# A change to a kernel

A Trainium2 kernel in raw Bass. Each change is traced through the code before it is run; then its result is given, and at the end why.

## The inputs

The reference program's inputs, by name, type and shape:

~~~text
x: float32 [4, 512, 512]
ctx_512: float32 [4, 512, 128]
mask_SxS2_bk1: bool [512, 512]
mask_BxS2_bf0: bool [4, 512]
g_xattn: float32 [1]
g_ffn: float32 [1]
L0_xattn_Wq: float32 [128, 128]
L0_xattn_bq: float32 [128]
L0_xattn_Wk: float32 [128, 128]
L0_xattn_bk: float32 [128]
L0_ffn_w_gate: float32 [2048, 512]
L0_ffn_w_up: float32 [2048, 512]
L0_ffn_w_down: float32 [512, 2048]
~~~

## The kernel

This version passes the check below. Parts that the changes do not touch are left out, as marked.

~~~python
from contextlib import ExitStack
import numpy as np
import concourse.bass as bass
from concourse import mybir
F32 = mybir.dt.float32
F16 = mybir.dt.float16
BF16 = mybir.dt.bfloat16
U8 = mybir.dt.uint8
ALU = mybir.AluOpType
ACT = mybir.ActivationFunctionType
AX = mybir.AxisListType
P = 128
B, S, D = 4, 512, 512
H = 128
I = 2048
TILES = S // P
T = B * TILES
KD = D // P
KI = I // P
NC = I // 512
CH = KD * 512
NH = 4
WARM = 8
EPS_LN = 1e-5
EPS_Q = 1e-5
QMAX = 127.0
LOW = 1536.0
ROUND = 1.5 * 2.0 ** 23
MAGIC = ROUND + float(0x6600)
MASKED = -1.5e35
NEG = -3.4028234663852886e38
SCALING = float(H) ** -0.5
GROUPS = [(0, 2), (2, 4), (4, 8), (8, 12), (12, 16)]
def group_of(t):
    return t // 2 if t < 4 else t // 4 + 1
def pair(p):
    return 2 * p, 2 * p + 2
def flamingo_block(nc, x, ctxT, attn_mask, pad_mask, gains, wqT, wkT, biases, w_gate, w_up, w_down, out):
    stack = ExitStack()
    with stack:
        def sb(name, shape, dt=F32):
            return stack.enter_context(nc.sbuf_tensor(name, shape, dt))
        def pb(name, shape, dt=F32):
            return stack.enter_context(nc.psum_tensor(name, shape, dt))
        def sem(name):
            return stack.enter_context(nc.semaphore(name))
        stage_a = sb("stage_a", [P, NC, CH])
        stage_b = sb("stage_b", [P, NC, CH])
        gate_w = sb("gate_w", [P, NC, KD, 512], BF16)
        up_w = sb("up_w", [P, NC, KD, 512], BF16)
        down_w = sb("down_w", [P, NC, KD, 512], BF16)
        abs_part = sb("abs_part", [P, 3, NC])
        wscale = sb("wscale", [P, 3])
        winv = sb("winv", [P, 3])
# ... lines 55 to 115 left out
        pD = pb("pD", [P, 512])
        pA = pb("pA", [P, 512])
        pT16 = [p[:, :].bitcast(F16).rearrange("p (k t) -> p k t", t=P) for p in pT]
        pA16 = pA[:, :].bitcast(F16).rearrange("p (k t) -> p k t", t=P)
        first_banks = [pA, pT[0], pT[1], pU[0]]
        x23 = stage_b[:, 0:2, :].rearrange("p n (j d) -> p (n j) d", d=D)
        def xt(t):
            return x01[:, t, :] if t < 2 * TILES else x23[:, t - 2 * TILES, :]
# ... lines 124 to 129 left out
        x_loaded = [sem(f"x_loaded{g}") for g in range(len(GROUPS))]
        w_loaded = [sem(f"w_loaded{n}") for n in range(3 * NC)]
        stored = sem("stored")
        consts = sem("consts")
# ... lines 134 to 139 left out
        wsum_done = sem("wsum_done")
        wsum_read = sem("wsum_read")
        wscale_done = sem("wscale_done")
        winv_done = sem("winv_done")
# ... lines 144 to 152 left out
        q_ready = sem("q_ready")
        k_ready = sem("k_ready")
        stats1_part = sem("stats1_part")
        stats1_done = sem("stats1_done")
# ... lines 157 to 159 left out
        score_done = sem("score_done")
        scored = sem("scored")
        masked = sem("masked")
        negb_ready = sem("negb_ready")
# ... lines 164 to 187 left out
        xT_done = sem("xT_done")
        xqT_ready = sem("xqT_ready")
        gate_done = sem("gate_done")
        up_done = sem("up_done")
# ... lines 192 to 205 left out
        HQ_BY = ["AP" if t < TILES else "VA" if t % TILES == 1 or t == T - 1 else "AA" for t in range(T)]
        def hq_count(who, t, h):
            return "".join(HQ_BY)[:2 * t + h + 1].count(who)
# ... lines 209 to 211 left out
        ABS_BY = ["AAAA", "AVAA", "AAAA"]
        ROUND_BY = ["PPPV", "PVPP", "PPPP"]
        SIGN_BY = ["VAVA", "VVAA", "AAAA"]
        def wait_ternary(engine, m, n):
            if SIGN_BY[m][n] == "A":
                engine.wait_ge(w_ready_act, count(SIGN_BY, "A", m, n))
            else:
                engine.wait_ge(w_ready_dve, count(SIGN_BY, "V", m, n))
        def count(table, who, m, n):
            return "".join(table)[:NC * m + n + 1].count(who)
        block = stack.enter_context(nc.Block())
        @block.sync
        def _(sp):
            def load_x(g):
                t0, t1 = GROUPS[g]
                b, j0, j1 = t0 // TILES, t0 % TILES, (t1 - 1) % TILES + 1
                if b >= 2:
                    wait_ternary(sp, 1, b - 2)
                dst = x01[:, t0:t1, :] if b < 2 else x23[:, t0 - 2 * TILES:t1 - 2 * TILES, :]
                src = x[b, j0 * P:j1 * P, :].rearrange("(j p) d -> p j d", p=P)
                sp.dma_start(dst, src).then_inc(x_loaded[g], 16)
            def load_ctx(b):
                if b >= 2:
                    sp.wait_ge(k_done, b - 1)
                sp.dma_start(ctx_s[:, b % 2, :], ctxT[b]).then_inc(ctx_loaded[b], 16)
            def load_w(m, n):
                if m == 2:
                    wait_ternary(sp, 0, n)
                sp.dma_start(stages[m][:, n, :], w_dram[m][n]).then_inc(w_loaded[NC * m + n], 16)
            def store(t):
                sp.wait_ge(final_ready, t + 1)
                b, j = divmod(t, TILES)
                sp.dma_start(out[b, j * P:(j + 1) * P, :], xt(t)).then_inc(stored, 16)
# ... lines 245 to 252 left out
            load_w(0, 3)
            for n in range(NC):
                load_w(1, n)
            load_ctx(1)
            load_x(2)
            for n in range(NC):
                load_w(2, n)
            load_ctx(2)
# ... lines 261 to 267 left out
        def _(pool):
            def pad_mask_bias(b0, b1):
                pool.tensor_scalar(pad_bias[:, b0:b1, :], pad_u8[:, b0 * S:b1 * S].rearrange("p (b t) -> p b t", t=S),
                                   MASKED, 1.0, ALU.mult, ALU.mult).then_inc(bias_made, 1)
            def attn_mask_bias(j0, j1):
                pool.tensor_scalar(attn_bias[:, j0:j1, :], attn_u8[:, j0 * S:j1 * S].rearrange("p (j t) -> p j t", t=S),
                                   MASKED, 1.0, ALU.mult, ALU.mult).then_inc(bias_made, 1)
            def mask(t):
                b, j = divmod(t, TILES)
                if t >= 2:
                    pool.wait_ge(masked, t - 1)
                pool.tensor_tensor(mask_bias[:, t % 2, :], attn_bias[:, j, :], pad_bias[:, b, :], ALU.add)\
                    .then_inc(mask_ready, 1)
            def rstd(g):
                t0, t1 = GROUPS[g]
                pool.wait_ge(stats1_done, t1)
                pool.tensor_scalar(ve1[:, t0:t1], mv1[:, t0:t1, 1], EPS_LN, 1.0, ALU.add, ALU.mult)\
                    .then_inc(ve1_done, 1)
                pool.wait_ge(ve1_done, g + 1)
                pool.tensor_tensor(rstd1[:, t0:t1], ve1[:, t0:t1], halves[:, 1:2].broadcast_to([P, t1 - t0]),
                                   ALU.pow).then_inc(rstd1_ready, 1)
            def residual1(t):
                probs_t = probs[:, t % TILES, :]
                pool.wait_ge(rgate_ready, group_of(t) + 1)
                pool.tensor_scalar(probs_t, probs_t, rgate[:, t:t + 1], 1.0, ALU.mult, ALU.mult).then_inc(gated, 1)
                pool.wait_ge(gated, t - TILES + 1)
                pool.tensor_tensor(xt(t), probs_t, xt(t), ALU.add).then_inc(x2_pool, 1)
            def std2(p):
                t0, t1 = pair(p)
                pool.wait_ge(stats2_done, t1)
                pool.tensor_scalar(ve2[:, t0:t1], mv2[:, t0:t1, 1], EPS_LN, 1.0, ALU.add, ALU.mult)\
                    .then_inc(ve2_done, 1)
                pool.wait_ge(ve2_done, p + 1)
                pool.tensor_tensor(sd2[:, t0:t1], ve2[:, t0:t1], halves[:, 0:1].broadcast_to([P, 2]),
                                   ALU.pow).then_inc(std2_ready, 1)
                pool.tensor_tensor(rs2[:, t0:t1], ve2[:, t0:t1], halves[:, 1:2].broadcast_to([P, 2]),
                                   ALU.pow).then_inc(std2_ready, 1)
            def centre(t):
                pool.wait_ge(stats2_done, t + 1)
                pool.tensor_scalar(probs[:, t % TILES, :], xt(t), mv2[:, t, 0:1], -1.0, ALU.subtract, ALU.mult)\
                    .then_inc(xm_pool, 1)
            def quantise_x(t):
                pool.wait_ge(ninv1_ready, t // 2 + 1)
                pool.wait_ge(xm_pool, t - TILES + 1)
                pool.tensor_scalar(probs[:, t % TILES, :], probs[:, t % TILES, :], ninv1[:, t:t + 1], MAGIC,
                                   ALU.mult, ALU.add).then_inc(xq_pool, 1)
            def gate_scales(p):
                t0, t1 = pair(p)
                pool.wait_ge(den1_done, p + 1)
                pool.wait_ge(std2_ready, 2 * p + 2)
                pool.tensor_tensor(xs[:, t0:t1], den1[:, t0:t1], rs2[:, t0:t1], ALU.mult).then_inc(xs_done, 1)
                if p == 0:
                    pool.wait_ge(ws127_done, 1)
                pool.wait_ge(xs_done, p + 1)
                pool.tensor_scalar(act_g[:, t0:t1], xs[:, t0:t1], ws127[:, 0:1], 1.0, ALU.mult, ALU.mult)\
                    .then_inc(act_g_ready, 1)
            def up_scales(p):
                t0, t1 = pair(p)
                if p == 0:
                    pool.wait_ge(ws127_done, 2)
                pool.tensor_scalar(act_u[:, t0:t1], xs[:, t0:t1], ws127[:, 1:2], 1.0, ALU.mult, ALU.mult)\
                    .then_inc(act_u_done, 1)
                pool.wait_ge(act_u_done, p + 1)
                pool.tensor_scalar(act_e[:, t0:t1], act_u[:, t0:t1], 1.0 / EPS_Q, 1.0, ALU.mult, ALU.mult)\
                    .then_inc(act_e_ready, 1)
            def weight_round(m, n):
                pool.wait_ge(winv_done, m + 1)
                pool.tensor_scalar(stages[m][:, n, :], stages[m][:, n, :], winv[:, m:m + 1], ROUND,
                                   ALU.mult, ALU.add).then_inc(w_round_pool, 1)
            def scale_out(t):
                if t == 0:
                    pool.wait_ge(down_k_done, 1)
                pool.wait_ge(den2_done, t + 1)
                pool.tensor_scalar(out_scale[:, t:t + 1], den2[:, t:t + 1], act_u[:, t:t + 1], down_k[:, :],
                                   ALU.mult, ALU.mult).then_inc(oscale_ready, 1)
            def quantise_hidden(t, h):
                pool.wait_ge(inv2_ready, t + 1)
                part = hid[:, t % NH, h * 1024:(h + 1) * 1024]
                pool.tensor_scalar(part, part, inv2[:, t:t + 1], MAGIC, ALU.mult, ALU.add).then_inc(hq_pool, 1)
            pool.memset(ones[:, :], 1.0).then_inc(consts, 1)
            pool.memset(round_c[:, :], ROUND).then_inc(consts, 1)
            pool.memset(nround_c[:, :], -ROUND).then_inc(consts, 1)
            pool.memset(magic_c[:, :], MAGIC).then_inc(consts, 1)
            pool.memset(halves[:, 0:1], 0.5).then_inc(consts, 1)
            pool.memset(halves[:, 1:2], -0.5).then_inc(consts, 1)
            pool.memset(ident32[:, :], 0.0).then_inc(ident_made, 1)
            pool.wait_ge(ident_made, 1)
            pool.affine_select(out=ident32[:, :], in_=ident32[:, :], compare_op=ALU.not_equal, fill=1.0,
                               base=0, pattern=[[-1, P]], channel_multiplier=1).then_inc(ident_made, 1)
            pool.wait_ge(ident_made, 2)
            pool.tensor_copy(ident[:, :], ident32[:, :]).then_inc(ident_made, 1)
            pool.wait_ge(consts, 6)
            pool.wait_ge(mask_loaded, 32)
            pad_mask_bias(0, 1)
            attn_mask_bias(0, 2)
            rstd(0)
            pool.wait_ge(bias_made, 2)
            mask(0)
            mask(1)
            attn_mask_bias(2, 4)
            pad_mask_bias(1, 4)
            pool.wait_ge(bias_made, 4)
            mask(2)
            mask(3)
            rstd(1)
            std2(0)
            weight_round(0, 0)
            weight_round(0, 1)
            gate_scales(0)
            weight_round(0, 2)
            mask(4)
            mask(5)
            std2(1)
            weight_round(1, 0)
            weight_round(1, 2)
            weight_round(1, 3)
            gate_scales(1)
            up_scales(0)
            up_scales(1)
            rstd(2)
            mask(6)
            for n in range(NC):
                weight_round(2, n)
            mask(7)
            scale_out(0)
            quantise_hidden(0, 1)
            scale_out(1)
            quantise_hidden(1, 1)
            residual1(4)
            residual1(5)
            scale_out(2)
            quantise_hidden(2, 1)
            centre(4)
            centre(5)
            std2(2)
            residual1(6)
            residual1(7)
            quantise_x(4)
            quantise_x(5)
            gate_scales(2)
            up_scales(2)
            centre(6)
            centre(7)
            std2(3)
            scale_out(3)
            quantise_hidden(3, 1)
            quantise_x(6)
            quantise_x(7)
            gate_scales(3)
            up_scales(3)
            rstd(3)
            mask(8)
            mask(9)
            for t in range(TILES, T):
                s, b = t % TILES, t // TILES
                a = TILES * (b + 1)
                p = a // 2
                more = b + 1 < B
                if s == 0 and b >= 2:
                    quantise_x(t + 2)
                    quantise_x(t + 3)
                    gate_scales(t // 2 + 1)
                    up_scales(t // 2 + 1)
                if more:
                    if s == 0:
                        mask(a + 2)
                    if s == 1:
                        mask(a + 3)
                    if s == 2:
                        residual1(a)
                        residual1(a + 1)
                        residual1(a + 2)
                        centre(a)
                        residual1(a + 3)
                        centre(a + 1)
                        std2(p)
                    if s == 3:
                        quantise_x(a)
                        quantise_x(a + 1)
                        gate_scales(p)
                        up_scales(p)
# ... lines 449 to 451 left out
                        if b + 2 < B:
                            rstd(b + 3)
                            mask(a + 4)
                            mask(a + 5)
                scale_out(t)
        @block.scalar
        def _(act):
            def weight_abs(m, n):
                act.wait_ge(w_loaded[NC * m + n], 16)
                act.activation(ternary[m][:, n, :, :].rearrange("p k n -> p (k n)"), stages[m][:, n, :], ACT.Abs,
                               accum_out=abs_part[:, m, n:n + 1]).then_inc(abs_act, 1)
            def weight_sign(m, n):
                if ROUND_BY[m][n] == "P":
                    act.wait_ge(w_round_pool, count(ROUND_BY, "P", m, n))
                else:
                    act.wait_ge(w_round_dve, count(ROUND_BY, "V", m, n))
                act.activation(ternary[m][:, n, :, :].rearrange("p k n -> p (k n)"), stages[m][:, n, :], ACT.Sign,
                               bias=nround_c[:, :]).then_inc(w_ready_act, 1)
            def q_copy(b):
                act.wait_ge(q_done, b + 1)
                if b >= 2:
                    act.wait_ge(score_done, TILES * (b - 1))
                act.activation(qT[:, b % 2, :], pA[:, :], ACT.Identity, scale=SCALING, bias=bqs[:, :])\
                    .then_inc(q_ready, 1)
            def k_copy(b):
                act.wait_ge(k_done, b + 1)
                act.activation(kT[:, b % 2, :], pA[:, :], ACT.Identity, bias=bias_s[:, 1:2]).then_inc(k_ready, 1)
            def exp(t):
                act.wait_ge(negb_ready, group_of(t) + 1)
                act.activation(probs[:, t % TILES, :], probs[:, t % TILES, :], ACT.Exp, scale=rstd1[:, t:t + 1],
                               bias=negb[:, t:t + 1], accum_out=sums[:, t:t + 1]).then_inc(exp_done, 1)
            def centre(t):
                act.wait_ge(stats2_done, t + 1)
                act.activation(probs[:, t % TILES, :], xt(t), ACT.Identity, scale=-1.0,
                               bias=mv2[:, t, 0:1]).then_inc(xm_act, 1)
            def quantise_x(t):
                act.wait_ge(ninv1_ready, t // 2 + 1)
                act.activation(probs[:, t % TILES, :], probs[:, t % TILES, :], ACT.Identity,
                               scale=ninv1[:, t:t + 1], bias=magic_c[:, :]).then_inc(xq_act, 1)
            def silu(t, n):
                c = NC * t + n
                if n == 0:
                    if t % 2 == 0:
                        act.wait_ge(act_g_ready, t // 2 + 1)
                    if t >= NH:
                        act.wait_ge(hidT_done, 2 * (t - NH) + 2)
                    if t == NH - 1:
                        act.wait_ge(bias_made, 4)
                act.wait_ge(gate_done, c + 1)
                act.activation(hid[:, t % NH, n * 512:(n + 1) * 512], pG[n % 2][:, :], ACT.Silu,
                               scale=act_g[:, t:t + 1]).then_inc(silu_done, 1)
            def quantise_hidden(t, h):
                act.wait_ge(inv2_ready, t + 1)
                part = hid[:, t % NH, h * 1024:(h + 1) * 1024]
                act.activation(part, part, ACT.Identity, scale=inv2[:, t:t + 1], bias=magic_c[:, :])\
                    .then_inc(hq_act, 1)
            def copy_hiddenT(t, h):
                act.wait_ge(hidT_done, 2 * t + h + 1)
                if t:
                    act.wait_ge(down_half, 2 * (t - 1) + h + 1)
                act.activation(hidT[:, 8 * h:8 * h + 8, :], pT16[h], ACT.Copy, bias=-LOW).then_inc(hidT_ready, 1)
            act.dma_start(wq_s[:, :], wqT).then_inc(wq_loaded, 16)
            act.dma_start(bias_s[:, :], biases).then_inc(bias_loaded, 16)
            act.dma_start(wk_s[:, :], wkT).then_inc(wk_loaded, 16)
            act.dma_start(tanh_raw[:, :], gains.broadcast_to([P, 2])).then_inc(gains_loaded, 16)
            act.wait_ge(gains_loaded, 16)
            act.activation(tanh_g[:, :], tanh_raw[:, :], ACT.Tanh).then_inc(tanh_done, 1)
            act.wait_ge(bqs_done, 1)
            q_copy(0)
            k_copy(0)
            weight_abs(0, 0)
            weight_abs(0, 1)
            exp(0)
            exp(1)
            weight_abs(0, 2)
            weight_abs(0, 3)
            centre(0)
            centre(1)
            exp(2)
            exp(3)
            act.wait_ge(consts, 6)
            weight_abs(1, 0)
            quantise_x(0)
            quantise_x(1)
            weight_sign(0, 1)
            weight_abs(1, 2)
            weight_abs(1, 3)
            silu(0, 0)
            silu(0, 1)
            weight_sign(0, 3)
            centre(2)
            centre(3)
            silu(0, 2)
            silu(0, 3)
            quantise_x(2)
            quantise_x(3)
            weight_sign(1, 2)
            silu(1, 0)
            silu(1, 1)
            weight_abs(2, 0)
            silu(1, 2)
            silu(1, 3)
            weight_abs(2, 1)
            weight_sign(1, 3)
            q_copy(1)
            weight_abs(2, 2)
            k_copy(1)
            weight_abs(2, 3)
            for n in range(NC):
                silu(2, n)
            quantise_hidden(0, 0)
            for n in range(NC):
                silu(3, n)
                weight_sign(2, n)
            copy_hiddenT(0, 0)
            copy_hiddenT(0, 1)
            quantise_hidden(1, 0)
            copy_hiddenT(1, 0)
            copy_hiddenT(1, 1)
            for t in range(TILES, 2 * TILES):
                exp(t)
            quantise_hidden(2, 0)
            q_copy(2)
            copy_hiddenT(2, 0)
            k_copy(2)
            quantise_hidden(3, 0)
            for t in range(TILES, T):
                s, b = t % TILES, t // TILES
                a = TILES * (b + 1)
                more = b + 1 < B
                silu(t, 0)
                copy_hiddenT(t - 2, 1)
                if s == 3 and b + 2 < B:
                    q_copy(b + 2)
                silu(t, 1)
                if t > TILES and HQ_BY[t - 1][0] == "A":
                    quantise_hidden(t - 1, 0)
                if s == 3 and b + 2 < B:
                    k_copy(b + 2)
                silu(t, 2)
                if t > TILES:
                    quantise_hidden(t - 1, 1)
                silu(t, 3)
                copy_hiddenT(t - 1, 0)
                if s == 1 and more:
                    for j in range(TILES):
                        exp(a + j)
            copy_hiddenT(T - 2, 1)
            quantise_hidden(T - 1, 1)
            for h in range(2):
                copy_hiddenT(T - 1, h)
        @block.tensor
        def _(pe):
            def weight_sum(m):
                pe.wait_ge(abs_act, count(ABS_BY, "A", m, NC - 1))
                if "V" in ABS_BY[m]:
                    pe.wait_ge(abs_dve, count(ABS_BY, "V", m, NC - 1))
                if m:
                    pe.wait_ge(wsum_read, m)
                pe.matmul(pD[:, 0:NC], ones[:, :], abs_part[:, m, :], start=True, stop=True)\
                  .then_inc(wsum_done, 1)
            def project_q(b):
                pe.wait_ge(ctx_loaded[b], 16)
                pe.matmul(pA[:, :], wq_s[:, :], ctx_s[:, b % 2, :], start=True, stop=True).then_inc(q_done, 1)
            def project_k(b):
                pe.wait_ge(q_ready, b + 1)
                pe.matmul(pA[:, :], wk_s[:, :], ctx_s[:, b % 2, :], start=True, stop=True).then_inc(k_done, 1)
            def score(t, bank):
                b, j = divmod(t, TILES)
                pe.matmul(bank[:, :], qT[:, b % 2, j * P:(j + 1) * P], kT[:, b % 2, :], start=True, stop=True)\
                  .then_inc(score_done, 1)
            def transpose_x(p):
                if p < 2:
                    pe.wait_ge(xq_act, 2 * p + 2)
                else:
                    pe.wait_ge(xq_pool, 2 * p + 2 - TILES)
                for i in range(2):
                    halves16 = probs[:, (2 * p + i) % TILES, :].bitcast(F16)\
                        .rearrange("p (c two) -> p c two", two=2)
                    for k in range(KD):
                        ins = pe.transpose(pA16[:, KD * i + k, :], halves16[:, k * P:(k + 1) * P, 0], ident[:, :])
                ins.then_inc(xT_done, 1)
            def gate(t, n):
                c = NC * t + n
                if n == 0 and t % 2 == 0:
                    pe.wait_ge(xqT_ready, t // 2 + 1)
                if t == 0:
                    wait_ternary(pe, 0, n)
                if c >= 2:
                    pe.wait_ge(silu_done, c - 1)
                for k in range(KD):
                    ins = pe.matmul(pG[n % 2][:, :], xqT[:, t // TILES % 2, t % TILES, k, :], gate_w[:, n, k, :],
                                    start=k == 0, stop=k == KD - 1)
                ins.then_inc(gate_done, 1)
            def up(t, n):
                c = NC * t + n
                if t == 0:
                    wait_ternary(pe, 1, n)
                if c >= 2:
                    pe.wait_ge(prod_done, c - 1)
                for k in range(KD):
                    ins = pe.matmul(pU[n % 2][:, :], xqT[:, t // TILES % 2, t % TILES, k, :], up_w[:, n, k, :],
                                    start=k == 0, stop=k == KD - 1)
                ins.then_inc(up_done, 1)
            def transpose_hidden(t, h):
                halves16 = hid[:, t % NH, :].bitcast(F16).rearrange("p (c two) -> p c two", two=2)
                if HQ_BY[t][h] == "A":
                    pe.wait_ge(hq_act, hq_count("A", t, h))
                elif HQ_BY[t][h] == "V":
                    pe.wait_ge(hq_dve, hq_count("V", t, h))
                else:
                    pe.wait_ge(hq_pool, hq_count("P", t, h))
                if t:
                    pe.wait_ge(hidT_ready, 2 * t + h - 1)
                for k in range(8):
                    c0 = (8 * h + k) * P
                    ins = pe.transpose(pT16[h][:, k, :], halves16[:, c0:c0 + P, 0], ident[:, :])
                ins.then_inc(hidT_done, 1)
            def down(t, quarter):
                if t == 0:
                    wait_ternary(pe, 2, quarter)
                elif quarter == 0:
                    pe.wait_ge(final_ready, t)
                if quarter % 2 == 0:
                    pe.wait_ge(hidT_ready, 2 * t + quarter // 2 + 1)
                for k in range(4 * quarter, 4 * quarter + 4):
                    ins = pe.matmul(pD[:, :], hidT[:, k, :], down_w[:, k // KD, k % KD, :],
                                    start=k == 0, stop=k == KI - 1)
                if quarter % 2 == 1:
                    ins.then_inc(down_half, 1)
            pe.wait_ge(consts, 1)
            for _ in range(WARM):
                pe.matmul(pU[1][:, 0:P], ones[:, :], ones[:, :], start=True, stop=True)
            pe.wait_ge(wq_loaded, 16)
            project_q(0)
            pe.wait_ge(wk_loaded, 16)
            project_k(0)
            pe.wait_ge(k_ready, 1)
            for t in range(TILES):
                score(t, first_banks[t])
            pe.wait_ge(consts, 6)
            pe.wait_ge(ident_made, 3)
            pe.wait_ge(scored, 1)
            weight_sum(0)
            transpose_x(0)
            gate(0, 0)
            gate(0, 1)
            weight_sum(1)
            gate(0, 2)
            gate(0, 3)
            pe.wait_ge(xqT_ready, 1)
            transpose_x(1)
            for n in range(NC):
                gate(1, n)
                up(0, n)
            pe.wait_ge(xqT_ready, 2)
            project_q(1)
            gate(2, 0)
            up(1, 0)
            project_k(1)
            gate(2, 1)
            up(1, 1)
            weight_sum(2)
            pe.wait_ge(k_ready, 2)
            score(4, pA)
            gate(2, 2)
            up(1, 2)
            gate(2, 3)
            up(1, 3)
            pe.wait_ge(scored, 5)
            score(5, pA)
            gate(3, 0)
            up(2, 0)
            transpose_hidden(0, 0)
            gate(3, 1)
            up(2, 1)
            pe.wait_ge(scored, 6)
            score(6, pA)
            transpose_hidden(0, 1)
            gate(3, 2)
            up(2, 2)
            gate(3, 3)
            up(2, 3)
            pe.wait_ge(scored, 7)
            score(7, pA)
            up(3, 0)
            up(3, 1)
            transpose_hidden(1, 0)
            pe.wait_ge(wsum_read, 3)
            down(0, 0)
            down(0, 1)
            up(3, 2)
            down(0, 2)
            transpose_hidden(1, 1)
            down(0, 3)
            up(3, 3)
            pe.wait_ge(scored, 2 * TILES)
            project_q(2)
            down(1, 0)
            down(1, 1)
            project_k(2)
            transpose_hidden(2, 0)
            down(1, 2)
            down(1, 3)
            pe.wait_ge(k_ready, 3)
            transpose_x(2)
            transpose_hidden(2, 1)
            pe.wait_ge(xqT_ready, 3)
            transpose_x(3)
            for t in range(TILES, T):
                s, b = t % TILES, t // TILES
                a = TILES * (b + 1)
                p = a // 2
                more = b + 1 < B
                if s == 2 and more:
                    gate(t, 0)
                    up(t, 0)
                    down(t - 2, 0)
                    down(t - 2, 1)
                    gate(t, 1)
                    up(t, 1)
                    down(t - 2, 2)
                    down(t - 2, 3)
                    gate(t, 2)
                    up(t, 2)
                    transpose_hidden(t - 1, 0)
                    gate(t, 3)
                    up(t, 3)
                    transpose_hidden(t - 1, 1)
                    continue
                gate(t, 0)
                up(t, 0)
                if s == 0 and more:
                    pe.wait_ge(k_ready, b + 2)
                    pe.wait_ge(xqT_ready, 2 * b + (1 if b >= 2 else 2))
                    score(a, pA)
                if s == 1 and more:
                    pe.wait_ge(scored, a + 2)
                    score(a + 2, pA)
                if s == 3 and b + 2 < B:
                    pe.wait_ge(scored, a + TILES)
                    project_q(b + 2)
                down(t - 2, 0)
                gate(t, 1)
                up(t, 1)
                if s == 0 and b >= 2:
                    if more:
                        pe.wait_ge(scored, a + 1)
                    transpose_x(t // 2 + 1)
                if s == 3 and b + 2 < B:
                    project_k(b + 2)
                down(t - 2, 1)
                gate(t, 2)
                up(t, 2)
                if s == 0 and more:
                    pe.wait_ge(scored, a + 1)
                    pe.wait_ge(xqT_ready, 2 * b + 2)
                    score(a + 1, pA)
                if s == 1 and more:
                    pe.wait_ge(scored, a + 3)
                    score(a + 3, pA)
                transpose_hidden(t - 1, 0)
                down(t - 2, 2)
                gate(t, 3)
                up(t, 3)
                transpose_hidden(t - 1, 1)
                if s == 3 and more:
                    if b + 2 < B:
                        pe.wait_ge(k_ready, b + 3)
                    else:
                        pe.wait_ge(scored, a + TILES)
                    transpose_x(p)
                down(t - 2, 3)
            for q in range(4):
                down(T - 2, q)
            for h in range(2):
                transpose_hidden(T - 1, h)
            for q in range(4):
                down(T - 1, q)
        @block.vector
        def _(dve):
            def stats1(t0, t1):
                dve.wait_ge(x_loaded[group_of(t0)], 16)
                for t in range(t0, t1):
                    dve.bn_stats(st1[:, t, :], xt(t)).then_inc(stats1_part, 1)
                for t in range(t0, t1):
                    dve.wait_ge(stats1_part, t + 1)
                    dve.bn_aggr(mv1[:, t, :], st1[:, t, :]).then_inc(stats1_done, 1)
            def score(t, bank):
                dve.wait_ge(score_done, t + 1)
                dve.wait_ge(stats1_done, t + 1)
                if t >= TILES:
                    dve.wait_ge(xT_done, (t - TILES) // 2 + 1)
                dve.scalar_tensor_tensor(probs[:, t % TILES, :], xt(t), mv1[:, t, 0:1], bank[:, :],
                                         ALU.subtract, ALU.mult).then_inc(scored, 1)
                dve.wait_ge(scored, t + 1)
                dve.wait_ge(mask_ready, t + 1)
                dve.tensor_tensor_reduce(probs[:, t % TILES, :], probs[:, t % TILES, :], mask_bias[:, t % 2, :],
                                         1.0, NEG, ALU.add, ALU.max, mx[:, t:t + 1]).then_inc(masked, 1)
            def exp_bias(g):
                t0, t1 = GROUPS[g]
                dve.wait_ge(masked, t1)
                dve.wait_ge(rstd1_ready, g + 1)
                dve.scalar_tensor_tensor(negb[:, t0:t1], mx[:, t0:t1], -1.0, rstd1[:, t0:t1], ALU.mult, ALU.mult)\
                   .then_inc(negb_ready, 1)
            def gate_sums(g):
                t0, t1 = GROUPS[g]
                dve.wait_ge(exp_done, t1)
                dve.scalar_tensor_tensor(ssum[:, t0:t1], mx[:, t0:t1], MASKED / 2, sums[:, t0:t1],
                                         ALU.is_gt, ALU.mult).then_inc(ssum_done, 1)
                dve.wait_ge(ssum_done, g + 1)
                dve.reciprocal(rsum[:, t0:t1], ssum[:, t0:t1]).then_inc(rsum_done, 1)
                dve.wait_ge(rsum_done, g + 1)
                dve.tensor_scalar(rgate[:, t0:t1], rsum[:, t0:t1], tanh_g[:, 0:1], None, ALU.mult)\
                   .then_inc(rgate_ready, 1)
            def residual1(t):
                dve.wait_ge(rgate_ready, group_of(t) + 1)
                dve.scalar_tensor_tensor(xt(t), probs[:, t % TILES, :], rgate[:, t:t + 1], xt(t),
                                         ALU.mult, ALU.add).then_inc(x2_dve, 1)
            def stats2(t):
                if t < TILES:
                    dve.wait_ge(x2_dve, t + 1)
                else:
                    dve.wait_ge(x2_pool, t - TILES + 1)
                dve.bn_stats(st2[:, t, :], xt(t)).then_inc(stats2_part, 1)
                dve.wait_ge(stats2_part, t + 1)
                dve.bn_aggr(mv2[:, t, :], st2[:, t, :]).then_inc(stats2_done, 1)
            def absmax_x(t):
                if t < TILES:
                    dve.wait_ge(xm_act, t + 1)
                else:
                    dve.wait_ge(xm_pool, t - TILES + 1)
                dve.tensor_reduce(am1[:, t:t + 1], probs[:, t % TILES, :], AX.X, ALU.max, apply_absolute_value=True)\
                   .then_inc(am1_done, 1)
            def inverse_x(p):
                t0, t1 = pair(p)
                dve.wait_ge(am1_done, t1)
                dve.wait_ge(std2_ready, 2 * p + 1)
                dve.scalar_tensor_tensor(den1[:, t0:t1], sd2[:, t0:t1], QMAX * EPS_Q, am1[:, t0:t1],
                                         ALU.mult, ALU.add).then_inc(den1_done, 1)
                dve.wait_ge(den1_done, p + 1)
                dve.reciprocal(rec1[:, t0:t1], den1[:, t0:t1]).then_inc(rec1_done, 1)
                dve.wait_ge(rec1_done, p + 1)
                dve.tensor_scalar(ninv1[:, t0:t1], rec1[:, t0:t1], -QMAX, None, ALU.mult).then_inc(ninv1_ready, 1)
            def reciprocal_scale(p):
                t0, t1 = pair(p)
                dve.wait_ge(act_e_ready, p + 1)
                dve.reciprocal(rec_e[:, t0:t1], act_e[:, t0:t1]).then_inc(rec_e_done, 1)
            def copy_xT(p):
                b = p // 2
                dve.wait_ge(xT_done, p + 1)
                if b >= 2:
                    dve.wait_ge(up_done, NC * (TILES * (b - 2) + 2 * (p % 2) + 2))
                dve.tensor_scalar(xqT[:, b % 2, 2 * (p % 2):2 * (p % 2) + 2, :, :].rearrange("p j k t -> p (j k) t"),
                                  pA16, -LOW, None, ALU.add).then_inc(xqT_ready, 1)
            def product(t, n):
                c = NC * t + n
                dve.wait_ge(up_done, c + 1)
                dve.wait_ge(silu_done, c + 1)
                part = hid[:, t % NH, n * 512:(n + 1) * 512]
                dve.tensor_tensor(part, pU[n % 2][:, :], part, ALU.mult).then_inc(prod_done, 1)
            def absmax_hidden(t, h):
                dve.wait_ge(prod_done, NC * t + 2 * h + 2)
                dve.tensor_reduce(am2[:, t, h:h + 1], hid[:, t % NH, h * 1024:(h + 1) * 1024], AX.X, ALU.max,
                                  apply_absolute_value=True).then_inc(am2_part, 1)
            def inverse_hidden(t):
                dve.wait_ge(am2_part, 2 * t + 2)
                dve.tensor_tensor(am2m[:, t:t + 1], am2[:, t, 0:1], am2[:, t, 1:2], ALU.max).then_inc(am2_done, 1)
                dve.wait_ge(am2_done, t + 1)
                dve.wait_ge(rec_e_done, t // 2 + 1)
                dve.scalar_tensor_tensor(den2[:, t:t + 1], am2m[:, t:t + 1], 1.0 / QMAX, rec_e[:, t:t + 1],
                                         ALU.mult, ALU.add).then_inc(den2_done, 1)
                dve.wait_ge(den2_done, t + 1)
                dve.reciprocal(inv2[:, t:t + 1], den2[:, t:t + 1]).then_inc(inv2_ready, 1)
            def quantise_hidden(t, h):
                dve.wait_ge(inv2_ready, t + 1)
                part = hid[:, t % NH, h * 1024:(h + 1) * 1024]
                dve.tensor_scalar(part, part, inv2[:, t:t + 1], MAGIC, ALU.mult, ALU.add).then_inc(hq_dve, 1)
            def residual2(t):
                dve.wait_ge(down_half, 2 * t + 2)
                dve.wait_ge(oscale_ready, t + 1)
                dve.scalar_tensor_tensor(xt(t), pD[:, :], out_scale[:, t:t + 1], xt(t), ALU.mult, ALU.add)\
                   .then_inc(final_ready, 1)
            def weight_abs(m, n):
                dve.wait_ge(w_loaded[NC * m + n], 16)
                dve.tensor_reduce(abs_part[:, m, n:n + 1], stages[m][:, n, :], AX.X, ALU.add,
                                  apply_absolute_value=True).then_inc(abs_dve, 1)
            def weight_scale(m):
                dve.wait_ge(wsum_done, m + 1)
                dve.tensor_reduce(wsum[:, m:m + 1], pD[:, 0:NC], AX.X, ALU.add).then_inc(wsum_read, 1)
                dve.wait_ge(wsum_read, m + 1)
                dve.tensor_scalar(wscale[:, m:m + 1], wsum[:, m:m + 1], 1.0 / (D * I), EPS_Q, ALU.mult, ALU.add)\
                   .then_inc(wscale_done, 1)
                dve.wait_ge(wscale_done, m + 1)
                dve.reciprocal(winv[:, m:m + 1], wscale[:, m:m + 1]).then_inc(winv_done, 1)
                if m < 2:
                    dve.tensor_scalar(ws127[:, m:m + 1], wscale[:, m:m + 1], 1.0 / QMAX, None, ALU.mult)\
                       .then_inc(ws127_done, 1)
                else:
                    dve.tensor_scalar(down_k[:, :], wscale[:, 2:3], tanh_g[:, 1:2], None, ALU.mult)\
                       .then_inc(down_k_done, 1)
            def weight_round(m, n):
                dve.wait_ge(winv_done, m + 1)
                dve.tensor_scalar(stages[m][:, n, :], stages[m][:, n, :], winv[:, m:m + 1], ROUND,
                                  ALU.mult, ALU.add).then_inc(w_round_dve, 1)
            def weight_ternary(m, n):
                chunk = ternary[m][:, n, :, :].rearrange("p k n -> p (k n)")
                if ROUND_BY[m][n] == "P":
                    dve.wait_ge(w_round_pool, count(ROUND_BY, "P", m, n))
                else:
                    dve.wait_ge(w_round_dve, count(ROUND_BY, "V", m, n))
                dve.tensor_scalar(chunk, stages[m][:, n, :], ROUND, 1.0, ALU.subtract, ALU.min).then_inc(w_upper, 1)
                dve.wait_ge(w_upper, count(SIGN_BY, "V", m, n))
                dve.tensor_scalar(chunk, chunk, -1.0, None, ALU.max).then_inc(w_ready_dve, 1)
            dve.wait_ge(bias_loaded, 16)
            dve.tensor_scalar(bqs[:, :], bias_s[:, 0:1], SCALING, None, ALU.mult).then_inc(bqs_done, 1)
            stats1(0, 2)
            score(0, first_banks[0])
            score(1, first_banks[1])
            exp_bias(0)
            stats1(2, 4)
            score(2, first_banks[2])
            dve.wait_ge(tanh_done, 1)
            gate_sums(0)
            residual1(0)
            residual1(1)
            stats2(0)
            stats2(1)
            score(3, first_banks[3])
            exp_bias(1)
            absmax_x(0)
            absmax_x(1)
            inverse_x(0)
            weight_scale(0)
            weight_round(0, 3)
            weight_ternary(0, 0)
            gate_sums(1)
            copy_xT(0)
            residual1(2)
            residual1(3)
            stats2(2)
            stats2(3)
            weight_abs(1, 1)
            weight_ternary(0, 2)
            weight_scale(1)
            absmax_x(2)
            absmax_x(3)
            inverse_x(1)
            weight_round(1, 1)
            weight_ternary(1, 0)
            weight_ternary(1, 1)
            copy_xT(1)
            stats1(4, 8)
            reciprocal_scale(0)
            reciprocal_scale(1)
            product(0, 0)
            product(0, 1)
            absmax_hidden(0, 0)
            product(0, 2)
            product(0, 3)
            absmax_hidden(0, 1)
            inverse_hidden(0)
            product(1, 0)
            product(1, 1)
            weight_scale(2)
            absmax_hidden(1, 0)
            score(4, pA)
            product(1, 2)
            product(1, 3)
            absmax_hidden(1, 1)
            inverse_hidden(1)
            score(5, pA)
            product(2, 0)
            product(2, 1)
            absmax_hidden(2, 0)
            score(6, pA)
            product(2, 2)
            product(2, 3)
            absmax_hidden(2, 1)
            inverse_hidden(2)
            score(7, pA)
            exp_bias(2)
            product(3, 0)
            product(3, 1)
            absmax_hidden(3, 0)
            product(3, 2)
            gate_sums(2)
            residual2(0)
            product(3, 3)
            absmax_hidden(3, 1)
            inverse_hidden(3)
            stats2(4)
            stats2(5)
            residual2(1)
            absmax_x(4)
            absmax_x(5)
            inverse_x(2)
            stats2(6)
            stats2(7)
            copy_xT(2)
            reciprocal_scale(2)
            absmax_x(6)
            absmax_x(7)
            inverse_x(3)
            copy_xT(3)
            reciprocal_scale(3)
            stats1(8, 12)
            for t in range(TILES, T):
                s, b = t % TILES, t // TILES
                a = TILES * (b + 1)
                p = a // 2
                g = b + 2
                more = b + 1 < B
                if t > TILES:
                    residual2(t - 3)
                product(t, 0)
                if t > TILES and HQ_BY[t - 1][0] == "V":
                    quantise_hidden(t - 1, 0)
                if more:
                    if s == 0:
                        score(a, pA)
                    if s == 1:
                        score(a + 2, pA)
                    if s == 3:
                        absmax_x(a)
                        absmax_x(a + 1)
                        inverse_x(p)
                if s == 2 and more:
                    gate_sums(g)
                product(t, 1)
                absmax_hidden(t, 0)
                if s == 0 and b >= 2:
                    copy_xT(t // 2 + 1)
                    reciprocal_scale(t // 2 + 1)
                product(t, 2)
                if more:
                    if s == 0:
                        score(a + 1, pA)
                    if s == 1:
                        score(a + 3, pA)
                        exp_bias(g)
                    if s == 2:
                        stats2(a)
                        stats2(a + 1)
                    if s == 3:
                        stats2(a + 2)
                        stats2(a + 3)
                product(t, 3)
                absmax_hidden(t, 1)
                inverse_hidden(t)
                if s == 3 and more:
                    copy_xT(p)
                    reciprocal_scale(p)
                    absmax_x(a + 2)
                    absmax_x(a + 3)
                    inverse_x(p + 1)
                    if b + 2 < B:
                        stats1(a + TILES, a + 2 * TILES)
            quantise_hidden(T - 1, 0)
            for t in range(T - 3, T):
                residual2(t)
_TRANSPOSED = ("ctx_512", "L0_xattn_Wq", "L0_xattn_Wk", "L0_ffn_w_gate", "L0_ffn_w_up", "L0_ffn_w_down")
def _laid_out(inputs):
    a = {name: np.asarray(v) for name, v in inputs.items()}
    for name in _TRANSPOSED:
        a[name] = np.swapaxes(a[name], -1, -2)
    for name in ("L0_ffn_w_gate", "L0_ffn_w_up"):
        a[name] = a[name].reshape(KD, P, NC, 512).transpose(2, 1, 0, 3).reshape(NC, P, CH)
    a["L0_ffn_w_down"] = a["L0_ffn_w_down"].reshape(NC, KD, P, 512).transpose(0, 2, 1, 3).reshape(NC, P, CH)
    a["mask_SxS2_bk1"] = a["mask_SxS2_bk1"].reshape(TILES, P, S).transpose(1, 0, 2).reshape(P, TILES * S)
    a["mask_BxS2_bf0"] = a["mask_BxS2_bf0"].reshape(1, B * S)
    a["gains"] = np.stack([a["g_xattn"].reshape(1), a["g_ffn"].reshape(1)], axis=1)
    a["biases"] = np.stack([a["L0_xattn_bq"], a["L0_xattn_bk"]], axis=1)
    return a
_INS = ["x", "ctx_512", "mask_SxS2_bk1", "mask_BxS2_bf0", "gains", "L0_xattn_Wq", "L0_xattn_Wk", "biases",
        "L0_ffn_w_gate", "L0_ffn_w_up", "L0_ffn_w_down"]
def kernel(**inputs):
# ... lines 1129 to 1133 left out
    for name in _INS:
        a = np.ascontiguousarray(laid[name])
        arrays[f"in_{name}"] = a
        args.append(nc.dram_tensor(f"in_{name}", a.shape, mybir.dt.from_np(a.dtype), kind="ExternalInput").ap())
    out = nc.dram_tensor("out", (B, S, D), F32, kind="ExternalOutput").ap()
# ... lines 1139 to 1142 left out
~~~

## The check

Each version is built for the chip and then run in the instruction-level simulator with its race detector on. The run must end, and the outputs must be finite and agree with the reference within bounds. A version can fail by a data race, a semaphore race, a deadlock, NaN or inf, wrong values, a read of memory that it has not written, or a refusal by the build. The simulator fills memory that was never written with NaN and refuses most reads of bytes that still belong to an earlier tile.

## Change 1, to the kernel above

~~~diff
--- before.py
+++ after.py
@@ -386,9 +386,9 @@
             up_scales(1)
             rstd(2)
             mask(6)
+            mask(7)
             for n in range(NC):
                 weight_round(2, n)
-            mask(7)
             scale_out(0)
             quantise_hidden(0, 1)
             scale_out(1)
@@ -538,11 +538,13 @@
             weight_abs(1, 3)
             silu(0, 0)
             silu(0, 1)
+            q_copy(1)
             weight_sign(0, 3)
             centre(2)
             centre(3)
             silu(0, 2)
             silu(0, 3)
+            k_copy(1)
             quantise_x(2)
             quantise_x(3)
             weight_sign(1, 2)
@@ -551,26 +553,31 @@
             weight_abs(2, 0)
             silu(1, 2)
             silu(1, 3)
+            weight_sign(1, 3)
             weight_abs(2, 1)
-            weight_sign(1, 3)
-            q_copy(1)
             weight_abs(2, 2)
-            k_copy(1)
             weight_abs(2, 3)
-            for n in range(NC):
-                silu(2, n)
+            silu(2, 0)
+            silu(2, 1)
             quantise_hidden(0, 0)
-            for n in range(NC):
-                silu(3, n)
-                weight_sign(2, n)
+            silu(2, 2)
+            silu(2, 3)
+            silu(3, 0)
             copy_hiddenT(0, 0)
+            weight_sign(2, 0)
+            silu(3, 1)
+            weight_sign(2, 1)
+            silu(3, 2)
             copy_hiddenT(0, 1)
+            weight_sign(2, 2)
             quantise_hidden(1, 0)
-            copy_hiddenT(1, 0)
-            copy_hiddenT(1, 1)
+            silu(3, 3)
+            weight_sign(2, 3)
             for t in range(TILES, 2 * TILES):
                 exp(t)
+            copy_hiddenT(1, 0)
             quantise_hidden(2, 0)
+            copy_hiddenT(1, 1)
             q_copy(2)
             copy_hiddenT(2, 0)
             k_copy(2)
@@ -697,65 +704,70 @@
             gate(0, 0)
             gate(0, 1)
             weight_sum(1)
+            pe.wait_ge(xqT_ready, 1)
+            project_q(1)
             gate(0, 2)
             gate(0, 3)
-            pe.wait_ge(xqT_ready, 1)
+            project_k(1)
+            gate(1, 0)
+            up(0, 0)
+            gate(1, 1)
+            up(0, 1)
+            pe.wait_ge(k_ready, 2)
             transpose_x(1)
-            for n in range(NC):
-                gate(1, n)
-                up(0, n)
+            gate(1, 2)
+            up(0, 2)
             pe.wait_ge(xqT_ready, 2)
-            project_q(1)
+            score(4, pA)
+            gate(1, 3)
+            up(0, 3)
+            pe.wait_ge(scored, 5)
+            score(5, pA)
             gate(2, 0)
             up(1, 0)
-            project_k(1)
+            weight_sum(2)
             gate(2, 1)
             up(1, 1)
-            weight_sum(2)
-            pe.wait_ge(k_ready, 2)
-            score(4, pA)
+            pe.wait_ge(scored, 6)
+            score(6, pA)
             gate(2, 2)
             up(1, 2)
+            transpose_hidden(0, 0)
             gate(2, 3)
             up(1, 3)
-            pe.wait_ge(scored, 5)
-            score(5, pA)
+            pe.wait_ge(scored, 7)
+            score(7, pA)
             gate(3, 0)
             up(2, 0)
-            transpose_hidden(0, 0)
+            transpose_hidden(0, 1)
             gate(3, 1)
             up(2, 1)
-            pe.wait_ge(scored, 6)
-            score(6, pA)
-            transpose_hidden(0, 1)
             gate(3, 2)
             up(2, 2)
+            transpose_hidden(1, 0)
             gate(3, 3)
             up(2, 3)
-            pe.wait_ge(scored, 7)
-            score(7, pA)
+            pe.wait_ge(wsum_read, 3)
             up(3, 0)
+            down(0, 0)
             up(3, 1)
-            transpose_hidden(1, 0)
-            pe.wait_ge(wsum_read, 3)
-            down(0, 0)
             down(0, 1)
+            transpose_hidden(1, 1)
             up(3, 2)
             down(0, 2)
-            transpose_hidden(1, 1)
+            up(3, 3)
             down(0, 3)
-            up(3, 3)
             pe.wait_ge(scored, 2 * TILES)
             project_q(2)
+            transpose_hidden(2, 0)
             down(1, 0)
             down(1, 1)
             project_k(2)
-            transpose_hidden(2, 0)
             down(1, 2)
+            transpose_hidden(2, 1)
             down(1, 3)
             pe.wait_ge(k_ready, 3)
             transpose_x(2)
-            transpose_hidden(2, 1)
             pe.wait_ge(xqT_ready, 3)
             transpose_x(3)
             for t in range(TILES, T):
@@ -1003,51 +1015,51 @@
             copy_xT(1)
             stats1(4, 8)
             reciprocal_scale(0)
-            reciprocal_scale(1)
             product(0, 0)
             product(0, 1)
             absmax_hidden(0, 0)
             product(0, 2)
+            score(4, pA)
             product(0, 3)
             absmax_hidden(0, 1)
             inverse_hidden(0)
+            score(5, pA)
             product(1, 0)
+            weight_scale(2)
+            reciprocal_scale(1)
             product(1, 1)
-            weight_scale(2)
+            score(6, pA)
             absmax_hidden(1, 0)
-            score(4, pA)
             product(1, 2)
             product(1, 3)
             absmax_hidden(1, 1)
             inverse_hidden(1)
-            score(5, pA)
+            score(7, pA)
+            exp_bias(2)
             product(2, 0)
             product(2, 1)
             absmax_hidden(2, 0)
-            score(6, pA)
             product(2, 2)
             product(2, 3)
             absmax_hidden(2, 1)
             inverse_hidden(2)
-            score(7, pA)
-            exp_bias(2)
+            gate_sums(2)
             product(3, 0)
             product(3, 1)
             absmax_hidden(3, 0)
             product(3, 2)
-            gate_sums(2)
-            residual2(0)
+            stats2(4)
             product(3, 3)
             absmax_hidden(3, 1)
             inverse_hidden(3)
-            stats2(4)
+            residual2(0)
             stats2(5)
-            residual2(1)
             absmax_x(4)
             absmax_x(5)
             inverse_x(2)
             stats2(6)
             stats2(7)
+            residual2(1)
             copy_xT(2)
             reciprocal_scale(2)
             absmax_x(6)
~~~

### Trace

1. The hunks, in order.
 - Pool: `mask(7)` moves ahead of `weight_round(2, n)` (mask_bias slot 1, masked, mask_ready).
 - ACT: `q_copy(1)` moves to after `silu(0, 1)` and `k_copy(1)` to after `silu(0, 3)` (pA, qT/kT slot 1). `weight_sign(1, 3)` moves ahead of `weight_abs(2, 1)`. The silus, signs, `quantise_hidden`, `copy_hiddenT` and exps of tiles 2 to 7 are interleaved anew.
 - PE: `project_q(1)`, `project_k(1)`, scores 4 to 7, `weight_sum(2)`, and the hidden transposes and downs of tiles 0 to 2 are moved. Banks: pA, pD, pT, pG, pU.
 - DVE: `reciprocal_scale(1)`, `weight_scale(2)`, scores 4 to 7, `exp_bias(2)`, `gate_sums(2)`, `stats2(4)`, `residual2(0)` and `residual2(1)` are moved.

2. Does any earlier pA content die unread? The new PE order on pA is `transpose_x(0)`, wait `xqT_ready` 1, `project_q(1)`, `project_k(1)`, wait `k_ready` 2, `transpose_x(1)`, wait `xqT_ready` 2, score 4. `copy_xT(0)` has read pA before `project_q(1)`. `project_k` waits `q_ready` 2, so `q_copy(1)` has read. `k_ready` 2 covers `k_copy(1)`, and `xqT_ready` 2 covers `copy_xT(1)`. Scores 5, 6 and 7 wait `scored` 5, 6 and 7, and `project_q(2)` waits 8. Every overwrite has its wait.

3. Are the operands ready for the early projection? `project_q(1)` waits `ctx_loaded[1]`. SP issues `load_ctx(1)` after `load_w(1, n)`, neither of which waits. Lines 245 to 252 are left out, but they precede work that was already needed. `load_ctx(2)` reuses slot 0 after `k_done` 1. Slot 1 of qT and kT has no earlier reader. Score 4 has both, since PE passed `q_ready` 2 and `k_ready` 2.

4. Can `q_copy(1)` block ACT in a cycle? It needs PE through `weight_sum(1)`, hence abs (1,0), (1,2) and (1,3), all earlier on ACT, and DVE `weight_abs(1, 1)`. The DVE work just before that is `gate_sums(1)` (exps 2 and 3, earlier on ACT), `copy_xT(0)` (`transpose_x(0)`, earlier on PE, with `quantise_x(0)` and `quantise_x(1)` earlier on ACT) and residual/stats for tiles 2 and 3. `gate(0, 0)` and `gate(0, 1)` need ternary (0,0) and (0,1): the first on DVE, the second is `weight_sign(0, 1)`, earlier on ACT. No cycle there.

5. `k_copy(1)` needs `k_done` 2, so `gate(0, 2)` and `gate(0, 3)`. `gate(0, 3)` waits `weight_sign(0, 3)`, which ACT issues before `silu(0, 2)`; its round (0,3) is early on DVE. `gate(0, 2)` needs DVE ternary (0,2), which precedes `absmax_x(2)`. `gate(0, 3)` needs silu_done 2, already issued. ACT then reaches `quantise_x(2)` and `quantise_x(3)`.

6. PE goes on with `gate(1, 0)`, `up(0, 0)`, `gate(1, 1)`, `up(0, 1)`, then `transpose_x(1)`. Ups 0 and 1 need ternary (1,0) and (1,1), both on DVE before `copy_xT(1)`. Their DVE predecessor `inverse_x(1)` needs centre 2 and 3, which ACT issues before `k_copy(1)`. `gate(1, 0)` (c=4) waits silu_done 3, and `gate(1, 1)` waits 4. `gate(1, n)` reads xqT tile 1, filled by `copy_xT(0)`; `copy_xT(1)` writes tiles 2 and 3 only.

7. Might the moved `weight_sign(1, 3)` starve `up(0, 3)`? Its A count is 4. On ACT it follows `silu(1, 3)`, which needs gate_done 8. `gate(1, 3)` stands before `up(0, 3)` on PE and waits silu_done 6. The `weight_abs(2, 0)` in between needs `load_w(2, 0)`, gated by ternary (0,0), long done. Sign order (0,1), (0,3), (1,2), (1,3), (2,0).. keeps the counts true.

8. DVE score 4 sits after `product(0, 2)`. PE issued `up(0, 2)` (prod_done 1) and then score 4, whose only pA wait is `xqT_ready` 2. `up(0, 3)` waits prod_done 2. Score 4 writes probs slot 0 after `xT_done` 1. Score 6 writes slot 2 and requires `xT_done` 2. stats1 for tiles 4 to 7 is earlier on DVE.

9. The middle stretch: score 5 follows `inverse_hidden(0)`. `up(1, 0)` (c=4) waits prod_done 3. `weight_sum(2)` needs abs_act 11; ACT reaches `weight_abs(2, 3)` before any silu of tile 2. `weight_scale(2)` follows `product(1, 0)`, matching PE, and `up(1, 1)` waits prod_done 4. `reciprocal_scale(1)` needs act_e_ready 2; Pool's `up_scales(1)` precedes `rstd(2)`. Its result is first used by `inverse_hidden(2)`, later on DVE. Score 6 follows `up(1, 1)` on PE and `product(1, 1)` on DVE.

10. Is `mask(7)` too early on Pool? It waits `masked` 6, made by DVE score 5, which stands before `weight_scale(2)`. The following `weight_round(2, 0)` needs winv_done 3, also later. Slot 1's last reader is that same score 5, so no overwrite race. DVE score 7 then finds mask_ready 8 without needing the rounds.

11. Tile 2 and 3 gates: `gate(2, 2)` waits silu_done 9, from `silu(2, 0)`. `transpose_hidden(0, 0)` waits hq_act 1, placed after `silu(2, 1)`. `gate(3, 0)` waits silu_done 11, from `silu(2, 2)`, which needs gate_done 11, issued before that transpose. `gate(3, 2)` waits 13, from `silu(3, 0)`. `copy_hiddenT(0, 0)` needs hidT_done 1, already issued. `transpose_hidden(0, 1)` needs Pool `quantise_hidden(0, 1)` after the four rounds; these need winv_done 3, which does not depend on it. `copy_hiddenT(0, 1)` needs hidT_done 2, issued before `gate(3, 1)`.

12. `transpose_hidden(1, 0)` waits hq_act 2 and hidT_ready 1. ACT issues `quantise_hidden(1, 0)` after `silu(3, 2)` (gate_done 15 is `gate(3, 2)`, earlier on PE). `gate(3, 3)` waits 14. `up(2, 2)` waits prod_done 9, after DVE score 7 and `exp_bias(2)`; score 7 was issued before `gate(3, 0)`.

13. Does `gate_sums(2)` before `product(3, 0)` close a loop? It needs exps 4 to 7, which follow `silu(3, 3)` (gate_done 16) and `weight_sign(2, 3)`, and precede `copy_hiddenT(1, 0)`. `gate(3, 3)` needs nothing of product (3,0). `up(3, 2)` first needs prod_done 13. `stats2(4)` needs Pool `residual1(4)`, which needs rgate_ready 3 and `quantise_hidden(1, 1)`, both reachable.

14. pD and hidT: `wsum_read` 3 precedes `down(0, 0)`. Down quarters need signs (2,n) and hidT_ready 1, 2. `copy_hiddenT(1, 0)` waits down_half 1 and (1,1) waits 2, so hidT halves are free. The pT transposes between down quarters use other banks, leaving pD's accumulation alone. `residual2(0)` waits down_half 2, and `down(1, 0)` waits final_ready 1.

15. The last part before the loop: `transpose_hidden(2, 0)` waits hidT_ready 3 and hq_act 3, both on ACT before `copy_hiddenT(1, 1)`. `q_copy(2)` finds q_done 3, then `copy_hiddenT(2, 0)` waits down_half 3 from `down(1, 1)`, which needs `residual2(0)` only. `project_k(2)` needs `q_copy(2)`, earlier than that copy. `transpose_hidden(2, 1)` waits hidT_ready 4 and hq_pool 3; Pool issues that before `centre(4)`. Hence `down(1, 3)` does not depend on the delayed `residual2(1)`, which needs down_half 4. `transpose_x(2)` needs `quantise_x(4)` and `quantise_x(5)`, reached via stats2 5 and `inverse_x(2)`; `stats2(5)` follows `residual2(0)`, whose down (0,3) is past. Stats 6 and 7 need Pool residuals after `std2(2)`. No ring forms.

16. Loop entry: `gate(4, 0)` needs silu_done 15 and xqT_ready 3; `down(2, 0)` needs final_ready 2, and `transpose_hidden(3, 0)` hidT_ready 5 and hq_act 4. The loop starts with the same totals of every counter; t = 10 and t = 15 run unchanged code.

17. Weighing: a reordering with no new operand. The riskiest new access is `project_q(1)` into pA between the two x transposes, closed by `pe.wait_ge(xqT_ready, 1)` before it and `pe.wait_ge(k_ready, 2)` before `transpose_x(1)`. No cycle and no unguarded overwrite was found. The left-out SP lines are the residual risk. The forecast is a pass.

Verdict before the run: it passes the check (chance of passing: 93 in 100).

### Result

The version passed the check.

## Why change 1 passed

A near version deadlocked:

~~~text
DeadlockException: Deadlock detected!
simulate(): machine quiescent with 29 timeline(s) still parked — deadlock:
  core 0 I-1090: parked on SemWait { wait: SyncWait { sync_type: semaphore, id: 193, ant_name: Some("hq_act"), wait_mode: sem_ge_imm, wait_value: Some(2), wait_reg: None }, receive_overhead_ns: 12 }
  core 0 I-223: parked on SemWait { wait: SyncWait { sync_type: semaphore, id: 161, ant_name: Some("rgate_ready"), wait_mode: sem_ge_imm, wait_value: Some(3), wait_reg: None }, receive_overhead_ns: 35 }
[cut]
~~~

From that version to this one:

~~~diff
--- before.py
+++ after.py
@@ -571,6 +571,6 @@
             copy_hiddenT(0, 1)
             weight_sign(2, 2)
+            quantise_hidden(1, 0)
             silu(3, 3)
-            quantise_hidden(1, 0)
             weight_sign(2, 3)
             for t in range(TILES, 2 * TILES):
~~~

The tightest spot is where ACT and PE meet around the tile 1 hidden transpose. PE runs `gate(3, 2)`, `up(2, 2)`, `transpose_hidden(1, 0)`, `gate(3, 3)`. That transpose waits `hq_act` 2, which only ACT's `quantise_hidden(1, 0)` supplies. `silu(3, 3)` waits `gate_done` 16, which only `gate(3, 3)` supplies. ACT must therefore issue the quantise before `silu(3, 3)`. The printed order does: its silu predecessor, `silu(3, 2)`, needs only `gate_done` 15, and `gate(3, 2)` stands before the transpose on PE.

The near version had the two swapped. ACT waited in `silu(3, 3)` for `gate(3, 3)`, and PE waited in the transpose for the quantise behind that silu. Its message prints `hq_act` at value 2, exactly this wait. The park on `rgate_ready` 3 is likely a consequence: `gate_sums(2)` needs exps 4 to 7, which stand after `silu(3, 3)` on ACT, so `residual1(4)` on Pool cannot start. The ACT park itself is not in the printed part of the message. The rule comes from the code: each engine works through its waits in program order, so a wait must not need an instruction that stands behind it through another engine. In the kernel before the change, `gate(3, 3)` preceded `transpose_hidden(1, 0)` on PE, which protected the later quantise.

On a chip. No chip run of this version is shown, and a pass in the simulator leaves that open.

The trace in hindsight. The forecast was right. Step 12 decided it: it matches `hq_act` 2 with the quantise after `silu(3, 2)`, and `gate_done` 15 with `gate(3, 2)`. It does not say that placing the quantise one line later would deadlock, and step 17 names `project_q(1)` as the riskiest access instead.

Step 15 is false in "which needs `residual2(0)` only": `down(1, 0)`, just ahead of `down(1, 1)`, also waits `hidT_ready` 3. `copy_hiddenT(1, 0)` supplies that earlier on ACT, so the conclusion stands. Step 1 is false in "silus" "of tiles 2 to 7": the silus in that hunk end at tile 3, only exps reach 4 to 7, and the `quantise_hidden` and `copy_hiddenT` calls moved there start at tile 0. Its "downs of tiles 0 to 2" is false too: the PE hunk moves hidden transposes of tiles 0 to 2 but downs of tile 0 only.

Step 3 rested partly on left-out SP lines; the pass settles that doubt for the simulator.

To carry over. When activations and transposes are interleaved anew across ACT and PE, check for each PE wait on an ACT result that no ACT instruction ahead of the producer waits on a matmul standing behind that PE wait.
